# A change to a kernel

A Trainium2 kernel in raw Bass. Each change is traced through the code before it is run; then its result is given, and at the end why.

## The inputs

From the reference program:

~~~python
kernel_name = 'mk_gps_d1_gnn_r8_85d112'
~~~

The reference program's inputs, by name, type and shape:

~~~text
x: float32 [1250, 1024]
src: int32 [40000]
dst: int32 [40000]
L0_gnn_rms_w: float32 [1024]
L0_gnn_W_down: float32 [1024, 256]
L0_gnn_Wl: float32 [256, 256]
L0_gnn_Wr: float32 [256, 256]
L0_gnn_att: float32 [4, 64]
L0_gnn_W_up: float32 [256, 1024]
L0_mix_Wq: float32 [1024, 1024]
L0_mix_bq: float32 [1024]
L0_mix_Wk: float32 [1024, 1024]
L0_mix_bk: float32 [1024]
L0_mix_Wv: float32 [1024, 1024]
L0_mix_bv: float32 [1024]
L0_mix_Wo: float32 [1024, 1024]
L0_mix_bo: float32 [1024]
L0_ffn_gate_w: float32 [512, 1024]
L0_ffn_up_w: float32 [512, 1024]
L0_ffn_down_w: float32 [1024, 512]
L0_ffn_s_in: float32 [1]
L0_ffn_s_in_down: float32 [1]
~~~

## The kernel

This version passes the check below. Parts that the changes do not touch are left out, as marked.

~~~python
from contextlib import ExitStack
import concourse.bass as bass
from concourse import mybir
ALU = mybir.AluOpType
ACT = mybir.ActivationFunctionType
AX = mybir.AxisListType
F32 = mybir.dt.float32
I32 = mybir.dt.int32
BF16 = mybir.dt.bfloat16
F32R = mybir.dt.float32r
ds = bass.ds
N, D = 1250, 1024
E = 40000
HID, HEADS = 256, 4
DH = HID // HEADS
FF = 512
P = 128
KC = D // P
C = 125
NC = N // C
EC = E // C
TE = 128
# ... lines 23 to 29 stand in the diff
PANELS = D // P
TILES = [(0, 418), (418, 416), (834, 416)]
SLOTS = 5
AGG_SLOTS = 6
LB = 2
ROWS_SPLIT = slice(0, 112), slice(112, C)
PERJ = 10
NJ = (NG - 1) // PERJ
BIG = 1.0e30
PAD_DST = 4000.0
EXPM = 0x7F800000
SLOPE = 0.2
# ... lines 42 to 48 stand in the diff
    nc.gpsimd.dma_start(k.xb_rows[C * c:C * c + C, :], a["L0_mix_bo"].rearrange("(a f) -> a f", a=1).to_broadcast([C, D]),
                        accum_op=ALU.add).then_inc(k.s_xbo, 16)
# ... lines 51 to 53 left out
class Steps:
    def __init__(self, eng, sem):
        self.eng, self.sem, self.base, self.n = eng, sem, 0, 0
    def mark(self, ins):
        self.n += 1
        ins.then_inc(self.sem, 1)
        return self.base + self.n
    def wait(self, value=None):
        self.eng.wait_ge(self.sem, self.base + self.n if value is None else value)
    def do(self, ins):
        self.mark(ins)
        self.wait()
def allocate(nc, ctx):
    k = Tensors()
    def sb(name, shape, dt=F32):
        return ctx.enter_context(nc.sbuf_tensor(name, shape, dt))
    def at(tensor, size):
        return nc.sbuf_base - size
    k.src_list = nc.dram_tensor("src_list", (ROWS, TE), I32, kind="Internal").ap()
# ... lines 73 to 79 stand in the diff
    k.s_scat = ctx.enter_context(nc.semaphore("s_scat"))
    k.s_rows = ctx.enter_context(nc.semaphore("s_rows"))
    k.s_loc = [ctx.enter_context(nc.semaphore(f"s_loc{i}")) for i in range(2)]
    k.s_raw = [ctx.enter_context(nc.semaphore(f"s_raw{i}")) for i in range(2)]
    k.s_gath = [ctx.enter_context(nc.semaphore(f"s_gath{i}")) for i in range(SLOTS)]
    k.s_xb = ctx.enter_context(nc.semaphore("s_xb"))
    k.s_xbo = ctx.enter_context(nc.semaphore("s_xbo"))
    k.s_part = ctx.enter_context(nc.semaphore("s_part"))
    k.s_fin = ctx.enter_context(nc.semaphore("s_fin"))
    k.s_phi = [ctx.enter_context(nc.semaphore(f"s_phi{i}")) for i in range(2)]
    k.s_xin = [ctx.enter_context(nc.semaphore(f"s_xin{i}")) for i in range(2)]
# ... lines 91 to 97 left out
    k.gate_q = nc.alloc_sbuf_tensor_at("gate_q", [P, 2, KC, KC, FF // KC], BF16, offset=late_at)
    late_at += 4 * KC * FF
    k.down_q = nc.alloc_sbuf_tensor_at("down_q", [P, KC, FF // P, P], BF16, offset=late_at)
    late_at += 2 * KC * FF
    k.own_rows = nc.alloc_sbuf_tensor_at("own_rows", [C, NC, HID], F32, offset=late_at)
# ... lines 103 to 115 stand in the diff
    k.score = sb("score", [P, PB * P, HEADS])
    k.kv = sb("kv", [P, PANELS + 1, P])
    misc = k.misc = sb("misc", [P, HID + 2 * PB * P])
    k.misc_at = at(misc, 4 * (HID + 2 * PB * P))
    k.att_b = misc[:, 0:HID]
    k.key_t = misc[:, HID:HID + PB * P].rearrange("p (b e) -> p b e", b=PB)
# ... lines 122 to 125 left out
    k.part_iota = sb("part_iota", [P, 1])
    k.w_tile = k.score[:, :, :].rearrange("p (a i) h -> p a (i h)", a=3)
    return k
def allocate_late(nc, ctx, k):
# ... lines 130 to 135 stand in the diff
    k.w_up = ctx.enter_context(nc.sbuf_tensor("w_up", [P, 2, D], F32))
    k.fs = ctx.enter_context(nc.sbuf_tensor("fs", [P, 8], F32))
    k.phi_c = ctx.enter_context(nc.sbuf_tensor("phi_c", [P, 2, KC, C], F32))
    k.x_bo = ctx.enter_context(nc.sbuf_tensor("x_bo", [C, 2, D], F32))
PANEL_ITEMS = [(j, role) for j in range(PANELS) for role in range(3)]
PANEL_NAMES = "L0_mix_Wk", "L0_mix_Wv", "L0_mix_Wq"
# ... lines 142 to 151 stand in the diff
                 ).then_inc(k.s_raw[i % 2], 16)
def prepare(nc, a, k):
    ident, ident_b, xr_parts = k.ident, k.ident_b, k.xr_parts
    self_score, src_idx, dst_local, key_t, chunk_row, att_b = k.self_score, k.src_idx, k.dst_local, k.key_t, k.chunk_row, k.att_b
    kv, bias_qkv, part_iota, src_list, dst_list, xl_rows = k.kv, k.bias_qkv, k.part_iota, k.src_list, k.dst_list, k.xl_rows
    local_rows, chunk_list, x_hi, x_lo = k.local_rows, k.chunk_list, k.x_hi, k.x_lo
    with ExitStack() as ctx:
        def S(name, shape, dt=F32):
            return ctx.enter_context(nc.sbuf_tensor(name, shape, dt))
        def ps(name, shape, dt=F32, ctx=ctx):
            return ctx.enter_context(nc.psum_tensor(name, shape, dt))
        def sem(name, ctx=ctx):
            return ctx.enter_context(nc.semaphore(name))
        XB, BATCHES = 7, [(0, 2), (2, 5), (5, NC)]
# ... lines 166 to 172 stand in the diff
        wd_lo = nc.alloc_sbuf_tensor_at("wd_lo", [P, KC, HID], F32R, offset=wd_at)
# ... lines 174 to 176 left out
        columns = S("columns", [4 * KC, P])
        ones = S("ones", [P, P])
# ... lines 179 to 183 left out
        shift = S("shift", [C, NC])
        wla = S("wla", [P, 2, HEADS])
        xd = S("xd", [C, 2, HID])
        xd_t = S("xd_t", [P, 2, 2, C])
# ... lines 188 to 194 stand in the diff
        o.src_i = S("src_i", [C, EC], I32)
        o.next_i = S("next_i", [C, EC], I32)
        o.dst_f = S("dst_f", [C, EC])
# ... lines 198 to 204 left out
        o.count = k.parts[0:C, 0:N]
        o.base = k.parts[0:C, N:2 * N]
        o.first = k.parts[0:C, 2 * N:3 * N]
        o.hit = k.parts[0:C, 3 * N:4 * N]
# ... lines 209 to 231 stand in the diff
        ps_d = ps("ps_d", [P, 512], ctx=ctx)
# ... lines 233 to 239 stand in the diff
        s_ocon = sem("s_ocon", ctx)
# ... lines 241 to 252 left out
        s_const = sem("s_const", ctx)
# ... lines 254 to 269 left out
        s_xd = sem("s_xd", ctx)
# ... lines 271 to 275 left out
        s_hi = sem("s_hi", ctx)
        s_parts = sem("s_parts", ctx)
# ... lines 278 to 285 left out
        s_cnt = sem("s_cnt", ctx)
        s_cntp = sem("s_cntp", ctx)
        s_tile = sem("s_tile", ctx)
        s_rows = k.s_rows
        s_local = sem("s_local", ctx)
        s_lt = sem("s_lt", ctx)
# ... lines 292 to 297 stand in the diff
            @block.sync
            def _(sp):
                dst1 = a["dst"].rearrange("(a e) -> a e", a=1)
                def load_x(c):
                    for part in ROWS_SPLIT:
                        sp.dma_start(x_rows[part, c % XB, :], a["x"][C * c:C * c + C, :][part, :]).then_inc(s_x[c], 16)
                load_x(0)
                for part in ROWS_SPLIT:
                    sp.dma_start(o.dst_i[part, :], a["dst"].rearrange("(p t) -> p t", p=C)[part, :]).then_inc(s_dsti, 16)
                for part in (slice(0, 112), slice(112, C - 1)):
                    sp.dma_start(o.next_i[part, :], a["dst"][1:E - EC + 1].rearrange("(p t) -> p t", t=EC)[part, :]).then_inc(s_dsti, 16)
# ... lines 309 to 317 left out
                for name, lst in (("src", src_list), ("dst", dst_list)):
                    flat = lst.rearrange("r t -> (r t)")
                    sp.dma_start(flat[0:E].rearrange("(p t) -> p t", p=C), a[name].rearrange("(p t) -> p t", p=C)).then_inc(s_list, 16)
                sp.dma_start(o.src_i[:, :], a["src"].rearrange("(p t) -> p t", p=C)).then_inc(s_src, 16)
                sp.wait_ge(s_pad, 2)
                for i, lst in enumerate((src_list, dst_list)):
                    flat = lst.rearrange("(a r) t -> a (r t)", a=1)
                    sp.dma_start(flat[:, E:ROWS * TE].rearrange("a (n w) -> a n w", w=PAD),
                                 pad_i[:, i:i + 1, :].to_broadcast([1, (ROWS * TE - E) // PAD, PAD])).then_inc(s_list, 16)
                for c in range(XB, NC):
                    sp.wait_ge(s_tr, c - XB + 1)
                    load_x(c)
# ... lines 330 to 336 stand in the diff
                sp.wait_ge(s_tr, NC)
# ... lines 338 to 340 left out
                for c in range(NC):
                    sp.wait_ge(s_xlr, c + 1)
                    for part in ROWS_SPLIT:
                        sp.dma_start(xl_rows[C * c:C * c + C, :][part, :], xl_keep[part, c, :]).then_inc(s_store[c % 2], 16)
# ... lines 345 to 349 left out
            def _(pool):
# ... lines 351 to 354 left out
                g.do(nc.gpsimd.memset(ident[:, :], 0.0))
                g.do(nc.gpsimd.affine_select(out=ident[:, :], in_=ident[:, :], compare_op=ALU.not_equal, fill=1.0,
                                             base=0, pattern=[[-1, P]], channel_multiplier=1))
                nc.gpsimd.tensor_copy(ident_b[:, :], ident[:, :]).then_inc(s_const, 1)
# ... lines 359 to 367 stand in the diff
                pool.wait_ge(s_flag, 1)
                with pool.If(pool.value_load(o.unsorted[0:1, 0:1]) > 0):
                    nc.gpsimd.iota(o.node_row, pattern=[[1, N]], base=0, channel_multiplier=0,
                                   allow_small_or_imprecise_dtypes=True).then_inc(s_ocon, 1)
                    nc.gpsimd.memset(o.before[:, :], 1.0).then_inc(s_ocon, 1)
                    pool.wait_ge(s_ocon, 3)
                    nc.gpsimd.affine_select(out=o.before[:, :], in_=o.before[:, :], compare_op=ALU.is_gt, fill=0.0, base=0,
                                            pattern=[[1, C]], channel_multiplier=-1).then_inc(s_ocon, 1)
# ... lines 376 to 390 left out
                pool.wait_ge(s_tile, 1)
                pool.wait_ge(s_list, 64)
                for b in range(PB):
                    for rows, lst in ((rows_d, dst_list), (rows_s, src_list)):
                        nc.gpsimd.indirect_dma_start(
                            out=rows[:, b, :], out_offset=None, in_=lst,
# ... lines 397 to 403 stand in the diff
                pe.wait_ge(s_ocon, 1)
                pe.wait_ge(s_bad, 1)
                pe.matmul(ps_c[:, 0:1], o.one_c[:, :], o.bad[:, :], start=True, stop=True).then_inc(s_sum, 1)
                pe.wait_ge(s_flag, 1)
                with pe.If(pe.value_load(o.unsorted[0:1, 0:1]) > 0):
                    pe.wait_ge(s_ocon, 4)
                    pe.wait_ge(s_hist, 1)
                    for bank, lhs in enumerate((o.before, o.one_c)):
# ... lines 412 to 424 stand in the diff
                        pe.wait_ge(s_lo, c - 1)
                    for kk in range(KC):
                        t = pe.transpose(ps_t[:, c % 2, kk // 4, (kk % 4) * C:(kk % 4) * C + C],
                                         x_rows[:, c % XB, kk * P:(kk + 1) * P], ident[0:C, 0:C])
                    t.then_inc(s_tr, 1)
                def down(c):
                    pe.wait_ge(s_lo, c + 1)
                    if c == 0:
# ... lines 433 to 442 stand in the diff
                        pe.matmul(ps_down[c % 2][0:C, 0:HID], x_lo[:, kk, nodes], wd_hi[:, kk, :], start=False, stop=False)
                        t = pe.matmul(ps_down[c % 2][0:C, 0:HID], x_hi[:, kk, nodes], wd_lo[:, kk, :],
                                      start=False, stop=(kk == KC - 1))
                    t.then_inc(s_down, 1)
                def xd_transposes(c):
                    if c:
                        pe.wait_ge(s_xdts, c)
                    if c < NC:
                        pe.wait_ge(s_xd, c + 1)
# ... lines 452 to 459 left out
                def left_right(c):
# ... lines 461 to 464 left out
                        pe.wait_ge(s_wlr, 32)
# ... lines 466 to 473 stand in the diff
                        chunk_counts()
                    if i == NC + 2:
                        pe.wait_ge(s_local, 2)
# ... lines 477 to 482 left out
            def _(act):
                for i, name in enumerate(("L0_gnn_rms_w", "L0_mix_bq", "L0_mix_bk", "L0_mix_bv")):
                    act.dma_start(columns[KC * i:KC * (i + 1), :], a[name].rearrange("(k p) -> k p", p=P)).then_inc(s_col_in, 16)
                act.dma_start(att06[:, :], a["L0_gnn_att"].rearrange("(a h) d -> a (h d)", a=1).to_broadcast([P, HID])).then_inc(s_att_in, 16)
                def root(n, i):
                    cs = slice(*BATCHES[n])
                    act.wait_ge(s_sq, 2 * n + i + 1)
                    act.activation(sm[:, 2 * i + 1, cs], sm[:, 2 * i, cs], ACT.Sqrt).then_inc(s_root, 1)
                def copy_xt(c):
# ... lines 492 to 499 left out
                def high_down():
                    act.wait_ge(s_wd, KC)
                    act.activation(wd_hi[:, :, :], wd[:, :, :], ACT.Copy).then_inc(s_wdh, 1)
                def copy_xd(c):
# ... lines 504 to 509 left out
                    act.activation(xd[:, c % 2, :], ps_down[c % 2][0:C, 0:HID], ACT.Copy, scale=rn[:, c:c + 1]).then_inc(s_xd, 1)
                def copy_xdt(c):
# ... lines 512 to 519 left out
                def copy_lr(c):
                    act.wait_ge(s_lr, c + 1)
                    if c >= 2:
                        act.wait_ge(s_rowx, c - 1)
                        act.wait_ge(s_parts, c - 1)
# ... lines 525 to 531 stand in the diff
                normalise(1)
                root(0, 1)
                root(1, 0)
                copy_xt(0)
                act.wait_ge(s_shift, 2)
                normalise(2)
                copy_xt(1)
                normalise(3)
# ... lines 540 to 546 stand in the diff
                        root(2, 1)
                        normalise(5)
                    if 4 <= i and i + 2 < NC:
                        normalise(i + 2)
# ... lines 551 to 557 stand in the diff
            def _(v):
                oq = Steps(v, s_ov)
                q = Steps(v, s_v)
                def moments(n):
                    first, end = BATCHES[n]
# ... lines 563 to 566 left out
                    q.wait()
                    for c in range(first, end):
                        q.mark(v.bn_aggr(mean_var[:, c, :], stats[:, c, :, :].rearrange("p a b -> p (a b)")))
                    q.wait()
                    q.do(v.tensor_scalar(sm[:, 0, first:end], mean_var[:, first:end, 1], 1e-5, None, ALU.add))
                    v.sem_inc(s_sq, 1)
                def inv_root(n, i, dst):
                    cs = slice(*BATCHES[n])
# ... lines 575 to 580 left out
                def layer_scale(n):
# ... lines 582 to 588 left out
                    v.sem_inc(s_shift, 1)
                    v.sem_inc(s_sq, 1)
                def rms_scale(n):
                    inv_root(n, 1, rn)
                    v.sem_inc(s_rn, 1)
# ... lines 594 to 604 left out
                with v.If(v.value_load(o.unsorted[0:1, 0:1]) > 0):
# ... lines 606 to 613 left out
                    v.sem_inc(s_hist, 1)
# ... lines 615 to 618 left out
                    oq.wait()
# ... lines 620 to 623 left out
                    oq.wait()
# ... lines 625 to 633 left out
                def low_part(c):
                    v.wait_ge(s_xt, c + 1)
                    for h in range(2):
                        part = slice(4 * h, 4 * h + 4), slice(C * c, C * c + C)
                        t = v.tensor_tensor(x_lo[:, part[0], part[1]], ps_t[:, c % 2, h, 0:4 * C].rearrange("p (k n) -> p k n", k=4),
                                            x_hi[:, part[0], part[1]].bitcast(F32), ALU.subtract)
# ... lines 640 to 663 stand in the diff
                moments(1)
# ... lines 665 to 672 left out
                low_part(1)
# ... lines 674 to 688 stand in the diff
                for b in range(PB):
                    q.do(v.tensor_scalar(cmp9[:, :], bounds[:, 1, :], pair_iota[:, b:b + 1], None, ALU.is_le, ALU.add,
                                         accum_out=chunk_of[:, b:b + 1]))
# ... lines 692 to 700 stand in the diff
                q.do(v.tensor_scalar(att06[:, :], att06[:, :], (1.0 + SLOPE) / 2, None, ALU.mult))
                v.wait_ge(s_wlr, 32)
                for kk in range(2):
                    q.do(v.tensor_tensor(att_l[:, :], wlr[:, kk, 0:HID], att06[:, :], ALU.mult))
                    q.do(v.tensor_reduce(wla[:, kk, :], att_l[:, :].rearrange("p (a b) -> p a b", b=DH), AX.X, ALU.add))
                v.sem_inc(s_wla, 1)
# ... lines 707 to 725 left out
            a["L0_ffn_down_w"]]
# ... lines 727 to 733 stand in the diff
    ITEMS = PANEL_ITEMS
    NI, NTILE = len(ITEMS), 3 * len(ITEMS)
    GU = NG - 2
    UNITS = [KC * NTILE * g // GU for g in range(GU)] + [KC * NTILE] * 3
    GS = 5
# ... lines 739 to 758 left out
    with ExitStack() as ctx:
        def sb(name, shape, dt=F32):
            return ctx.enter_context(nc.sbuf_tensor("score_" + name, shape, dt))
        def ps(name, shape):
            return ctx.enter_context(nc.psum_tensor("score_" + name, shape, F32))
        def sem(name):
            return ctx.enter_context(nc.semaphore("score_" + name))
        early = sb("early", [P, 8 * KC * P // 4 + 2 * LB * GP * TE // 2])
# ... lines 767 to 775 stand in the diff
        k_t = sb("k_t", [P, N])
        v_t = sb("v_t", [P, N])
# ... lines 778 to 781 left out
        ps_x = ps("ps_x", [P, 2, 2, 512])
# ... lines 783 to 786 left out
        s_loc, s_raw = k.s_loc, k.s_raw
# ... lines 788 to 805 left out
        with nc.Block() as block:
            @block.sync
            def _(sp):
                sp.sem_clear(k.old_sems)
                def local(b):
                    sp.wait_ge(s_mt, LB * (b - 1))
# ... lines 812 to 846 left out
                for i in range(GS):
                    sp.wait_ge(s_kept[i], 16 * len(range(i, NG, GS)))
# ... lines 849 to 861 left out
            def _(pe):
                chunk_regs = [[pe.alloc_register(f"score_chunk{i}_{q}") for q in range(GP)] for i in range(2)]
# ... lines 864 to 881 stand in the diff
                        t, kk = m // KC, m % KC
                        i = t // 3
                        lo, width = TILES[t % 3]
# ... lines 885 to 894 left out
                def rows_of(n, what, j, i):
                    lo, count = BATCH[i]
# ... lines 897 to 911 left out
                cs = chunks_of(0)
                for g in range(LAST_G + 1):
# ... lines 914 to 928 left out
                    cs = following
# ... lines 930 to 936 stand in the diff
                    act.wait_ge(s_dist, g + 1)
                    act.activation(mask_t[:, g % 2, :], mask_t[:, g % 2, :].bitcast(F32), ACT.Relu, bias=1.0, scale=-1.0
# ... lines 939 to 942 left out
                def high(i):
# ... lines 944 to 946 left out
                    act.activation(w_hi[:, i % 2, :, :], w_raw[:, i % 2, :, :], ACT.Copy).then_inc(s_whi, 1)
                def out_tile(t):
                    j, role = ITEMS[t // 3]
                    lo, width = TILES[t % 3]
                    acc = ps_m[:, t % 3, 0:width]
                    act.wait_ge(s_mix, t + 1)
                    if role == ROLE_V:
                        if j:
                            act.wait_ge(s_t, t_index["v", j - 1, 2] + 1)
                        act.activation(v_t[:, lo:lo + width], acc, ACT.Identity, bias=bias_qkv[:, 2, j:j + 1]).then_inc(s_out, 1)
# ... lines 957 to 960 left out
                    if role == ROLE_K:
# ... lines 962 to 964 left out
                        act.activation(k_t[:, lo:lo + width], acc, ACT.Relu, bias=bias_qkv[:, 1, j:j + 1]).then_inc(s_out, 1)
                    else:
# ... lines 967 to 970 left out
                        act.activation(q_tile[:, qn % 3, 0:width], acc, ACT.Relu, bias=bias_qkv[:, 0, j:j + 1]).then_inc(s_out, 1)
# ... lines 972 to 1047 left out
def maxima(nc, a, k):
    key = k.key_t
    with ExitStack() as ctx:
        def sb(name, shape, dt=F32):
            return ctx.enter_context(nc.sbuf_tensor("max_" + name, shape, dt))
        def ps(name, shape):
            return ctx.enter_context(nc.psum_tensor("max_" + name, shape, F32))
        def sem(name):
            return ctx.enter_context(nc.semaphore("max_" + name))
# ... lines 1057 to 1064 left out
        same = sb("same", [P, PB, TE - 1])
        ends = sb("ends", [P, PB, 4, HEADS])
        in_parts = lambda name, n, at: nc.alloc_sbuf_tensor_at("max_" + name, [HEADS, n, PB * P], F32, offset=k.parts_at + 4 * PB * P * at)
        rows, on, cond = in_parts("rows", 4, 0), in_parts("on", 3, 4), in_parts("cond", 6, 7)
# ... lines 1069 to 1083 left out
        s_const = sem("s_const")
# ... lines 1085 to 1094 left out
        s_prob = sem("s_prob")
        flat = lambda t: t.rearrange("p a b -> p (a b)")
# ... lines 1097 to 1109 stand in the diff
                pool.wait_ge(s_wm, 1)
                nc.gpsimd.partition_all_reduce(k.w_scale[:, 0, :], k.w_scale[:, 1, :], P, bass.bass_isa.ReduceOp.max)
# ... lines 1112 to 1274 left out
        q.do(v.tensor_reduce(self.amax, self.blocks(x), AX.X, ALU.max, apply_absolute_value=True))
# ... lines 1276 to 1284 left out
        q.do(v.scalar_tensor_tensor(out=self.blocks(a), in0=self.blocks(x), scalar=scale_up, in1=self.wide(3),
                                    op0=ALU.mult, op1=ALU.mult))
# ... lines 1287 to 1299 left out
def aggregate(nc, a, k):
    w_rows = weight_rows(a)
    ident = k.ident
    ext_flat = k.ext[:, :, :].rearrange("p i w -> p (i w)")
    NW = 3 * NJ
    GS, OS = AGG_SLOTS, 4
    DQ = 2
# ... lines 1307 to 1312 left out
    with ExitStack() as ctx:
        def sb(name, shape, dt=F32):
            return ctx.enter_context(nc.sbuf_tensor("agg_" + name, shape, dt))
        def ps(name, shape):
            return ctx.enter_context(nc.psum_tensor("agg_" + name, shape, F32))
        def sem(name):
            return ctx.enter_context(nc.semaphore("agg_" + name))
# ... lines 1320 to 1327 left out
        zeros, node_iota = k.zeros, k.node_iota
# ... lines 1329 to 1361 left out
        with nc.Block() as block:
            @block.sync
            def _(sp):
# ... lines 1365 to 1391 left out
                for i, name in enumerate(("L0_ffn_s_in", "L0_ffn_s_in_down")):
                    sp.dma_start(k.fs[:, i:i + 1], a[name].rearrange("(a f) -> a f", a=1).to_broadcast([P, 1])).then_inc(k.s_fin, 16)
# ... lines 1394 to 1420 left out
            def _(pe):
                for b in range(6):
                    pe.matmul(ps_o[0:C, b, :], zeros[:, 0:C], zeros[:, :], start=True, stop=False, skip_group_check=True)
# ... lines 1424 to 1430 stand in the diff
                    pe.wait_ge(s_weigh, g + 1)
                    for q in range(GP):
# ... lines 1433 to 1453 left out
                def turn(n):
# ... lines 1455 to 1457 left out
                    pe.wait_ge(s_prod, m + 1)
# ... lines 1459 to 1464 stand in the diff
                        if g == TURN_AT[n]:
# ... lines 1466 to 1471 left out
                    cs = following
# ... lines 1473 to 1482 left out
            def _(act):
                def scale_rows(g):
                    act.wait_ge(s_load[g % GS], 16 * (g // GS + 1))
                    for q in range(DQ, GP):
                        for h in range(HEADS):
                            part = gath[:, g % GS, q, h * DH:(h + 1) * DH]
                            t = act.activation(part, part, ACT.Copy, scale=k.prob[:, g * GP + q, h:h + 1])
                    t.then_inc(s_scaled, 1)
                def out_piece(p):
# ... lines 1492 to 1494 left out
                    act.activation(piece[:, :], ps_y, ACT.Copy).then_inc(s_piece, 1)
                def out_tile(n):
                    kind, j = n // 8, n % 8
                    act.wait_ge(s_dense, n + 1)
                    if kind == 2:
                        act.activation(k.down_q[:, j, :, :], ps_w, ACT.Copy).then_inc(s_out, 1)
# ... lines 1501 to 1631 left out
        def sb(name, shape, dt=F32):
            return ctx.enter_context(nc.sbuf_tensor("fin_" + name, shape, dt))
        def ps(name, shape, dt=F32):
            return ctx.enter_context(nc.psum_tensor("fin_" + name, shape, dt))
        def sem(name):
            return ctx.enter_context(nc.semaphore("fin_" + name))
# ... lines 1638 to 1655 left out
        total, minus, spread, std, var, inv, newton, rstd, shift = (root[:, i:i + 1] for i in range(9))
# ... lines 1657 to 1881 left out
~~~

## The check

Each version is built for the chip and then run in the instruction-level simulator with its race detector on. The run must end, and the outputs must be finite and agree with the reference within bounds. A version can fail by a data race, a semaphore race, a deadlock, NaN or inf, wrong values, a read of memory that it has not written, or a refusal by the build. The simulator fills memory that was never written with NaN and refuses most reads of bytes that still belong to an earlier tile.

## Change 1, to the kernel above

~~~diff
--- before.py
+++ after.py
@@ -23,7 +23,9 @@
 NT = -(-E // TE)
 ROWS = NT + 3
 GP = 4
-NPAIR = -(-(NT + NC - 1) // GP) * GP
+NS, HALF = 2 * NC, 64
+START = [C * (i // 2) + HALF * (i % 2) for i in range(NS)]
+NPAIR = -(-(NT + NS - 1) // GP) * GP
 NG = NPAIR // GP
 PB = 3
 XW = HID + HEADS
@@ -42,7 +44,7 @@
 EXTW = 18
 BIASED = 6
 EARLY = [KC, 3, 3, 3, 3] + [0] * (NC - 5)
-assert NC * C == N and NJ * PERJ + 1 == NG and NPAIR <= PB * P
+assert NC * C == N and NJ == 8 and NPAIR <= PB * P
 class Tensors:
     pass
 def add_bias(nc, a, k, c):
@@ -73,7 +75,7 @@
     k.dst_list = nc.dram_tensor("dst_list", (ROWS, TE), I32, kind="Internal").ap()
     k.xl_rows = nc.dram_tensor("xl_rows", (N, XW), F32, kind="Internal").ap()
     k.local_rows = nc.dram_tensor("local_rows", (PB * P, TE), BF16, kind="Internal").ap()
-    k.chunk_list = nc.dram_tensor("chunk_list", (PB, P), I32, kind="Internal").ap()
+    k.chunk_list = nc.dram_tensor("chunk_list", (2 * PB, P), I32, kind="Internal").ap()
     k.edge_rows = nc.dram_tensor("edge_rows", (NG, P, GP * XW), F32, kind="Internal").ap()
     k.phi_rows = nc.dram_tensor("phi_rows", (PANELS, P, N), F32, kind="Internal").ap()
     k.xb_rows = nc.dram_tensor("xb_rows", (N, D), F32, kind="Internal").ap()
@@ -103,13 +105,15 @@
     assert late_at + 4 * NC * HID <= x_at + 8 * KC * N
     k.ident = sb("ident", [P, P])
     k.ident_b = sb("ident_b", [P, P], BF16)
-    width = max(NC * 2 * HID, NPAIR * EXTW)
+    width = max(NS * HID + 3 * HID, NPAIR * EXTW)
     parts = k.parts = sb("parts", [P, width])
     k.parts_at = at(parts, 4 * width)
     k.ext = nc.alloc_sbuf_tensor_at("ext", [P, NPAIR, EXTW], F32R, offset=at(parts, 4 * width))
     k.w_peak = nc.alloc_sbuf_tensor_at("w_peak", [P, 512], F32, offset=at(parts, 4 * width) + 4 * NC * 2 * HID)
     assert NC * 2 * HID + 512 <= width
-    k.xr_parts = parts[0:C, 0:NC * 2 * HID].bitcast(F32R).rearrange("p (c s w) -> p c s w", c=NC, s=2)
+    k.xr_parts = parts[:, 0:NS * HID].bitcast(F32R).rearrange("p (s w) -> p s w", s=NS)
+    k.xr_both = nc.alloc_sbuf_tensor_at("xr_both", [C, 2, HID], F32R, offset=k.parts_at + 4 * NS * HID)
+    k.shift = nc.alloc_sbuf_tensor_at("shift", [P, HID], F32R, offset=k.parts_at + 4 * NS * HID + 8 * HID)
     k.self_score = sb("self_score", [C, NC, HEADS])
     k.dst_local = sb("dst_local", [P, PB * P])
     k.chunk_row = sb("chunk_row", [1, PB * P], I32)
@@ -130,6 +134,8 @@
     k.s_load = [ctx.enter_context(nc.semaphore(f"s_load{i}")) for i in range(AGG_SLOTS)]
     k.agg_gath = ctx.enter_context(nc.sbuf_tensor("agg_gath", [P, AGG_SLOTS, GP, XW], F32))
     k.prob = ctx.enter_context(nc.sbuf_tensor("prob", [P, PB * P, HEADS], F32))
+    k.chunk_late = ctx.enter_context(nc.sbuf_tensor("chunk_late", [1, PB * P], I32))
+    k.s_chunk = ctx.enter_context(nc.semaphore("s_chunk"))
     k.node_iota = ctx.enter_context(nc.sbuf_tensor("node_iota", [P, C], F32))
     k.zeros = ctx.enter_context(nc.sbuf_tensor("zeros", [1, 512], BF16))
 def allocate_last(nc, ctx, k):
@@ -142,10 +148,9 @@
 def local_load(sp, k, b):
     groups = min(LB, NG - LB * b)
     flat = k.local_rows.rearrange("(a r) t -> a (r t)", a=1)
-    for part in ROWS_SPLIT:
-        sp.dma_start(k.local_bc[part, b % 2, 0:groups, :].rearrange("p g t -> p (g t)"),
-                     flat[:, LB * b * GP * TE:(LB * b + groups) * GP * TE].to_broadcast([part.stop - part.start, groups * GP * TE])
-                     ).then_inc(k.s_loc[b % 2], 16)
+    sp.dma_start(k.local_bc[:, b % 2, 0:groups, :].rearrange("p g t -> p (g t)"),
+                 flat[:, LB * b * GP * TE:(LB * b + groups) * GP * TE].to_broadcast([P, groups * GP * TE])
+                 ).then_inc(k.s_loc[b % 2], 16)
 def weight_load(sp, a, k, i):
     j, role = PANEL_ITEMS[i]
     sp.dma_start(k.w_raw[:, i % 2, :, :], a[PANEL_NAMES[role]].rearrange("(k p) o -> p k o", p=P)[:, :, j * P:(j + 1) * P]
@@ -166,7 +171,7 @@
         rows_at = -(-nc.sbuf_base // 32) * 32
         x_rows = S("x_rows", [C, XB, D])
         k.w_raw = nc.alloc_sbuf_tensor_at("w_raw", [P, 2, KC, P], F32, offset=rows_at)
-        k.local_bc = nc.alloc_sbuf_tensor_at("local_bc", [C, 2, LB, GP * TE], BF16, offset=rows_at + 8 * KC * P)
+        k.local_bc = nc.alloc_sbuf_tensor_at("local_bc", [P, 2, LB, GP * TE], BF16, offset=rows_at + 8 * KC * P)
         xl_keep = S("xl_keep", [C, NC, XW])
         wd_at = -(-nc.sbuf_base // 32) * 32
         wd = S("wd", [P, KC, HID])
@@ -188,7 +193,7 @@
         xr = S("xr", [C, 2, HID])
         att06 = S("att06", [P, HID])
         att_l = S("att_l", [P, HID])
-        zsum = S("zsum", [C, HID])
+        zsum = att_l[0:C, :]
         zred = S("zred", [C, HEADS])
         o = Tensors()
         o.dst_i = S("dst_i", [C, EC], I32)
@@ -209,23 +214,28 @@
         o.before = S("before", [C, C])
         o.one_c = S("one_c", [C, P])
         scratch = S("scratch", [C, EC])
-        counts = S("counts", [C, NC - 1])
-        bounds = S("bounds", [P, 2, NC - 1])
+        counts = S("counts", [C, NS - 1])
+        bounds = S("bounds", [P, 2, NS - 1])
         pair_iota = S("pair_iota", [P, PB])
         chunk_of = S("chunk_of", [P, PB])
-        chunk_125 = S("chunk_125", [P, PB])
-        cmp9 = S("cmp9", [P, NC - 1])
-        nine = S("nine", [P, NC - 1])
+        first_of = S("first_of", [P, PB])
+        chunk_c = S("chunk_c", [P, PB])
+        odd = S("odd", [P, PB])
+        place = S("place", [P, PB])
+        size_of = S("size_of", [P, PB])
+        cmp9 = S("cmp9", [P, NS - 1])
+        nine = S("nine", [P, NS - 1])
+        iota_64 = S("iota_64", [P, 1])
         tile_of = S("tile_of", [P, PB])
         tile_i = S("tile_i", [P, PB], I32)
-        chunk_i = S("chunk_i", [P, PB], I32)
+        chunk_i = S("chunk_i", [P, 2 * PB], I32)
         rows_d = S("rows_d", [P, PB, TE], I32)
         rows_s = S("rows_s", [P, PB, TE], I32)
         rows_df = S("rows_df", [P, PB, TE])
         rows_sf = S("rows_sf", [P, PB, TE])
         local_t = S("local_t", [P, PB, TE])
         local_b = S("local_b", [P, PB, TE], BF16)
-        valid = S("valid", [P, PB, TE])
+        valid = key_t
         PAD = 64
         pad_i = S("pad_i", [1, 2, PAD], I32)
         ps_t = ps("ps_t", [P, 2, 2, 512], ctx=ctx)
@@ -233,7 +243,7 @@
         ps_s = ps("ps_s", [P, 512], ctx=ctx)
         ps_lr = ps("ps_lr", [P, 512], ctx=ctx)
         ps_c = ps("ps_c", [P, 512], ctx=ctx)
-        ps_down = ps_d, ps_c
+        ps_down = ps_d, ps_d
         banks = [ps_t[0:C, 0, 0, :], ps_t[0:C, 0, 1, :], ps_t[0:C, 1, 0, :], ps_t[0:C, 1, 1, :], ps_d[0:C, :], ps_s[0:C, :]]
         o_ps = banks[0:3], banks[3:6]
         s_src = sem("s_src", ctx)
@@ -292,6 +302,8 @@
         s_col = sem("s_col", ctx)
         s_col_in = sem("s_col_in", ctx)
         s_lst = sem("s_lst", ctx)
+        s_tm = sem("s_tm", ctx)
+        s_tcp = sem("s_tcp", ctx)
         s_crow = sem("s_crow", ctx)
         k.old_sems = range(s_src.num, s_crow.num + 1)
         with nc.Block() as block:
@@ -330,7 +342,7 @@
                 sp.wait_ge(s_tile, 2)
                 sp.dma_start(chunk_list.rearrange("b p -> p b"), chunk_i[:, :], allow_slow_non_contiguous=True).then_inc(s_crow, 16)
                 sp.wait_ge(s_crow, 16)
-                sp.dma_start(chunk_row[:, :], chunk_list.rearrange("(a b) p -> a (b p)", a=1)).then_inc(s_crow, 16)
+                sp.dma_start(chunk_row[:, :], chunk_list[0:PB, :].rearrange("(a b) p -> a (b p)", a=1)).then_inc(s_crow, 16)
                 sp.wait_ge(s_local, 1)
                 sp.dma_start(local_rows.rearrange("(b p) t -> p b t", b=PB), local_b[:, :, :]).then_inc(s_crow, 16)
                 sp.wait_ge(s_crow, 48)
@@ -359,9 +371,14 @@
                 nc.gpsimd.memset(ones[:, :], 1.0).then_inc(s_const, 1)
                 nc.gpsimd.iota(pair_iota[:, :], pattern=[[P, PB]], base=0, channel_multiplier=1,
                                allow_small_or_imprecise_dtypes=True).then_inc(s_const, 1)
-                nc.gpsimd.iota(part_iota[:, :], pattern=[[1, 1]], base=0, channel_multiplier=-1,
-                               allow_small_or_imprecise_dtypes=True).then_inc(s_const, 1)
-                nc.gpsimd.iota(nine[:, :], pattern=[[1, NC - 1]], base=1, channel_multiplier=0,
+                g.do(nc.gpsimd.iota(part_iota[:, :], pattern=[[1, 1]], base=0, channel_multiplier=-1,
+                                    allow_small_or_imprecise_dtypes=True))
+                g.do(nc.gpsimd.tensor_scalar(iota_64[:, :], part_iota[:, :], 0.5 - HALF, float(HALF), ALU.is_le, ALU.mult))
+                nc.gpsimd.tensor_tensor(part_iota[:, :], part_iota[:, :], iota_64[:, :], ALU.add).then_inc(s_const, 1)
+                nc.gpsimd.tensor_scalar(k.shift[:, 0:HALF], ident[:, 0:HALF], 0.0, None, ALU.mult).then_inc(s_const, 1)
+                nc.gpsimd.tensor_copy(k.shift[:, HALF:HALF + P], ident[:, :]).then_inc(s_const, 1)
+                nc.gpsimd.tensor_scalar(k.shift[:, HALF + P:], ident[:, 0:HALF], 0.0, None, ALU.mult).then_inc(s_const, 1)
+                nc.gpsimd.iota(nine[:, :], pattern=[[1, NS - 1]], base=1, channel_multiplier=0,
                                allow_small_or_imprecise_dtypes=True).then_inc(s_const, 1)
                 nc.gpsimd.memset(kv[:, :, :], 0.0).then_inc(s_const, 1)
                 g = Steps(pool, s_now)
@@ -397,7 +414,7 @@
                             in_offset=bass.IndirectOffsetOnAxis(ap=tile_i[:, b:b + 1], axis=0)).then_inc(s_rows, 16)
                 for c in range(NC):
                     pool.wait_ge(s_hi, c + 1)
-                    nc.gpsimd.tensor_tensor(xr_parts[:, c, 1, :], xr[:, c % 2, :], xr_parts[:, c, 0, :].bitcast(F32),
+                    nc.gpsimd.tensor_tensor(k.xr_both[:, 1, :], xr[:, c % 2, :], k.xr_both[:, 0, :].bitcast(F32),
                                             ALU.subtract).then_inc(s_parts, 1)
             @block.tensor
             def _(pe):
@@ -412,13 +429,13 @@
                         for i, (lo, width) in enumerate(TILES):
                             m = pe.matmul(o_ps[bank][i][:, 0:width], lhs[:, 0:C], o.count[:, lo:lo + width], start=True, stop=True)
                     m.then_inc(s_base, 1)
-                pe.wait_ge(s_const, 6)
+                pe.wait_ge(s_const, 9)
                 pe.wait_ge(s_col_in, 64)
                 pe.transpose(ps_lr[:, 0:4 * KC], columns[:, :], ident[0:4 * KC, 0:4 * KC]).then_inc(s_col, 1)
                 pe.wait_ge(s_sorted, 1)
                 def chunk_counts():
                     pe.wait_ge(s_cnt, 1)
-                    pe.matmul(ps_c[:, 0:NC - 1], ones[0:C, :], counts[:, :], start=True, stop=True).then_inc(s_cntp, 1)
+                    pe.matmul(ps_c[:, 0:NS - 1], ones[0:C, :], counts[:, :], start=True, stop=True).then_inc(s_cntp, 1)
                 def transposes(c):
                     pe.wait_ge(s_norm, c + 1)
                     if c >= 2:
@@ -433,10 +450,8 @@
                         pe.wait_ge(s_wd, KC)
                         pe.wait_ge(s_wdh, 1)
                         pe.wait_ge(s_wdl, 1)
-                    if c == 1:
-                        pe.wait_ge(s_tile, 1)
-                    if c >= 2:
-                        pe.wait_ge(s_xd, c - 1)
+                    if c:
+                        pe.wait_ge(s_xd, c)
                     for kk in range(KC):
                         nodes = slice(C * c, C * c + C)
                         pe.matmul(ps_down[c % 2][0:C, 0:HID], x_hi[:, kk, nodes], wd_hi[:, kk, :], start=(kk == 0), stop=False)
@@ -466,8 +481,20 @@
                     for kk in range(2):
                         t = pe.matmul(ps_lr[0:C, :], xd_t[:, c % 2, kk, :], wlr[:, kk, :], start=(kk == 0), stop=(kk == 1))
                     t.then_inc(s_lr, 1)
-                for i in range(NC + 4):
-                    for lag, stage in ((0, transposes), (2, down), (3, xd_transposes), (4, left_right)):
+                def half_rows(c):
+                    pe.wait_ge(s_parts, c + 1)
+                    if c:
+                        pe.wait_ge(s_tcp, c)
+                    else:
+                        pe.wait_ge(s_tile, 1)
+                    for h, rows in enumerate((slice(0, HALF), slice(HALF, C))):
+                        for i in range(2):
+                            at = HALF * (1 + h - i)
+                            t = pe.matmul(ps_c[:, h * HID:(h + 1) * HID], k.shift[rows, at:at + P], k.xr_both[rows, i, :],
+                                          start=(i == 0), stop=(i == 1))
+                    t.then_inc(s_tm, 1)
+                for i in range(NC + 5):
+                    for lag, stage in ((0, transposes), (2, down), (3, xd_transposes), (5, half_rows), (4, left_right)):
                         if 0 <= i - lag < NC + (stage is xd_transposes):
                             stage(i - lag)
                     if i == 2:
@@ -525,7 +552,13 @@
                     act.activation(xl_keep[:, c, 0:HID], ps_lr[0:C, 0:HID], ACT.Copy)
                     act.activation(xr[:, c % 2, :], ps_lr[0:C, HID:], ACT.Copy).then_inc(s_xlr, 1)
                     act.wait_ge(s_xlr, c + 1)
-                    act.activation(xr_parts[:, c, 0, :], xr[:, c % 2, :], ACT.Copy).then_inc(s_hi, 1)
+                    if c:
+                        act.wait_ge(s_tm, c)
+                    act.activation(k.xr_both[:, 0, :], xr[:, c % 2, :], ACT.Copy).then_inc(s_hi, 1)
+                def copy_halves(c):
+                    act.wait_ge(s_tm, c + 1)
+                    act.activation(xr_parts[:, 2 * c:2 * c + 2, :].rearrange("p s w -> p (s w)"), ps_c[:, 0:2 * HID], ACT.Copy
+                                   ).then_inc(s_tcp, 1)
                 root(0, 0)
                 act.wait_ge(s_shift, 1)
                 normalise(0)
@@ -540,7 +573,7 @@
                 high_down()
                 root(1, 1)
                 normalise(4)
-                for i in range(2, NC + 4):
+                for i in range(2, NC + 5):
                     if i == 4:
                         root(2, 0)
                         act.wait_ge(s_shift, 3)
@@ -551,7 +584,7 @@
                     if i == 6:
                         flat = lambda t: t.rearrange("n d -> (n d)").rearrange("(r w) -> r w", w=1000)
                         act.dma_start(flat(k.xb_rows), flat(a["x"])).then_inc(k.s_xb, 16)
-                    for lag, stage in ((0, copy_xt), (2, copy_xd), (3, copy_xdt), (4, copy_lr)):
+                    for lag, stage in ((0, copy_xt), (2, copy_xd), (3, copy_xdt), (4, copy_lr), (5, copy_halves)):
                         if 0 <= i - lag < NC + (stage is copy_xdt):
                             stage(i - lag)
             @block.vector
@@ -640,24 +673,31 @@
                     t.then_inc(s_lo, 1)
                 def tables(c):
                     v.wait_ge(s_xlr, c + 1)
-                    q.do(v.tensor_tensor(zsum[:, :], xl_keep[:, c, 0:HID], xr[:, c % 2, :], ALU.add))
+                    q.do(v.tensor_tensor(zsum, xl_keep[:, c, 0:HID], xr[:, c % 2, :], ALU.add))
                     v.sem_inc(s_rowx, 1)
-                    q.do(v.scalar_tensor_tensor(out=zsum[:, :], in0=zsum[:, :], scalar=-1.0, in1=zsum[:, :], op0=ALU.mult, op1=ALU.max))
-                    q.do(v.tensor_tensor(zsum[:, :], zsum[:, :], att_b[0:C, :], ALU.mult))
-                    q.do(v.tensor_reduce(zred[:, :], zsum[:, :].rearrange("p (a b) -> p a b", b=DH), AX.X, ALU.add))
+                    q.do(v.scalar_tensor_tensor(out=zsum, in0=zsum, scalar=-1.0, in1=zsum, op0=ALU.mult, op1=ALU.max))
+                    q.do(v.tensor_tensor(zsum, zsum, att_b[0:C, :], ALU.mult))
+                    q.do(v.tensor_reduce(zred[:, :], zsum.rearrange("p (a b) -> p a b", b=DH), AX.X, ALU.add))
                     q.do(v.tensor_tensor(self_score[:, c, :], zred[:, :], xl_keep[:, c, HID:XW], ALU.add))
                 def pair_lists():
                     v.wait_ge(s_rows, 16 * 6)
                     q.mark(v.tensor_copy(rows_sf[:, :, :], rows_s[:, :, :]))
                     q.do(v.tensor_copy(rows_df[:, :, :], rows_d[:, :, :]))
                     for b in range(PB):
-                        q.mark(v.tensor_scalar(local_t[:, b, :], rows_df[:, b, :], chunk_125[:, b:b + 1], None, ALU.subtract))
+                        q.mark(v.tensor_scalar(local_t[:, b, :], rows_df[:, b, :], first_of[:, b:b + 1], None, ALU.subtract))
                     q.wait()
                     q.do(v.tensor_copy(local_b[:, :, :], local_t[:, :, :]))
-                    v.sem_inc(s_local, 2)
+                    v.sem_inc(s_local, 1)
                     q.do(v.tensor_scalar(valid[:, :, :], local_t[:, :, :], 0.0, None, ALU.is_ge))
-                    q.do(v.scalar_tensor_tensor(out=valid[:, :, :], in0=local_t[:, :, :], scalar=float(C), in1=valid[:, :, :],
-                                                op0=ALU.is_lt, op1=ALU.mult))
+                    for b in range(PB):
+                        q.mark(v.scalar_tensor_tensor(out=valid[:, b, :], in0=local_t[:, b, :], scalar=size_of[:, b:b + 1],
+                                                      in1=valid[:, b, :], op0=ALU.is_lt, op1=ALU.mult))
+                    q.wait()
+                    for b in range(PB):
+                        q.mark(v.scalar_tensor_tensor(out=local_t[:, b, :], in0=local_t[:, b, :], scalar=place[:, b:b + 1],
+                                                      in1=valid[:, b, :], op0=ALU.add, op1=ALU.mult))
+                    q.wait()
+                    v.sem_inc(s_local, 1)
                     q.do(v.scalar_tensor_tensor(out=key_t[:, :, :], in0=rows_df[:, :, :], scalar=1.0, in1=valid[:, :, :],
                                                 op0=ALU.add, op1=ALU.mult))
                 v.sem_inc(s_sorted, 1)
@@ -674,15 +714,18 @@
                 v.wait_ge(s_wdh, 1)
                 v.tensor_tensor(wd_lo[:, :, :], wd[:, :, :], wd_hi[:, :, :].bitcast(F32), ALU.subtract).then_inc(s_wdl, 1)
                 rms_scale(0)
-                for c in range(NC - 1):
-                    q.do(v.tensor_scalar(scratch[:, :], o.dst_f[:, :], float(C * (c + 1)), None, ALU.is_lt, ALU.add,
-                                         accum_out=counts[:, c:c + 1]))
-                v.sem_inc(s_cnt, 1)
+                def count(first, end):
+                    for i in range(first, end):
+                        q.do(v.tensor_scalar(scratch[:, :], o.dst_f[:, :], float(START[i + 1]), None, ALU.is_lt, ALU.add,
+                                             accum_out=counts[:, i:i + 1]))
+                count(0, NC)
                 low_part(2)
                 rms_scale(1)
+                count(NC, NS - 1)
+                v.sem_inc(s_cnt, 1)
                 v.wait_ge(s_cntp, 1)
-                v.wait_ge(s_const, 6)
-                q.do(v.tensor_scalar(bounds[:, 0, :], ps_c[:, 0:NC - 1], 1.0 / TE, 63.5 / TE, ALU.mult, ALU.subtract))
+                v.wait_ge(s_const, 9)
+                q.do(v.tensor_scalar(bounds[:, 0, :], ps_c[:, 0:NS - 1], 1.0 / TE, 63.5 / TE, ALU.mult, ALU.subtract))
                 q.do(v.tensor_scalar(bounds[:, 1, :], bounds[:, 0, :], 12582912.0, 12582912.0, ALU.add, ALU.subtract))
                 q.do(v.tensor_scalar(bounds[:, 0, :], bounds[:, 1, :], float(NT - 1), None, ALU.min))
                 q.do(v.tensor_tensor(bounds[:, 1, :], bounds[:, 0, :], nine[:, :], ALU.add))
@@ -692,9 +735,19 @@
                 q.do(v.tensor_tensor(tile_of[:, :], pair_iota[:, :], chunk_of[:, :], ALU.subtract))
                 q.do(v.tensor_scalar(tile_i[:, :], tile_of[:, :], float(ROWS - 1), None, ALU.min))
                 v.sem_inc(s_tile, 1)
-                q.do(v.tensor_copy(chunk_i[:, :], chunk_of[:, :]))
+                q.mark(v.tensor_copy(chunk_i[:, 0:PB], chunk_of[:, :]))
+                q.do(v.tensor_scalar(chunk_c[:, :], chunk_of[:, :], 0.5, 0.25, ALU.mult, ALU.subtract))
+                q.do(v.tensor_scalar(chunk_c[:, :], chunk_c[:, :], 12582912.0, 12582912.0, ALU.add, ALU.subtract))
+                q.do(v.tensor_copy(chunk_i[:, PB:], chunk_c[:, :]))
                 v.sem_inc(s_tile, 1)
-                q.do(v.tensor_scalar(chunk_125[:, :], chunk_of[:, :], float(C), None, ALU.mult))
+                q.do(v.scalar_tensor_tensor(out=odd[:, :], in0=chunk_c[:, :], scalar=-2.0, in1=chunk_of[:, :],
+                                            op0=ALU.mult, op1=ALU.add))
+                q.mark(v.tensor_scalar(first_of[:, :], chunk_c[:, :], float(C), None, ALU.mult))
+                q.mark(v.tensor_scalar(place[:, :], odd[:, :], float(HALF), 1.0, ALU.mult, ALU.add))
+                q.mark(v.tensor_scalar(size_of[:, :], odd[:, :], float(C - 2 * HALF), float(HALF), ALU.mult, ALU.add))
+                q.wait()
+                q.do(v.scalar_tensor_tensor(out=first_of[:, :], in0=odd[:, :], scalar=float(HALF), in1=first_of[:, :],
+                                            op0=ALU.mult, op1=ALU.add))
                 v.wait_ge(s_att_in, 16)
                 v.tensor_scalar(att_b[:, :], att06[:, :], (1.0 - SLOPE) / 2, None, ALU.mult).then_inc(s_att, 1)
                 v.wait_ge(s_att, 1)
@@ -727,7 +780,7 @@
 def score(nc, a, k):
     chunk_row, xr_parts, src_idx, xl_rows, local_rows = k.chunk_row, k.xr_parts, k.src_idx, k.xl_rows, k.local_rows
     x_hi, x_lo, kv, bias_qkv, att_b, ident = k.x_hi, k.x_lo, k.kv, k.bias_qkv, k.att_b, k.ident
-    xr_flat = xr_parts.rearrange("p c s w -> p (c s w)")
+    xr_flat = xr_parts.rearrange("p s w -> p (s w)")
     w_rows = weight_rows(a)
     BATCH = [(0, 4), (4, 4), (8, 2)]
     ROLE_K, ROLE_V, ROLE_Q = 0, 1, 2
@@ -767,9 +820,9 @@
         w_raw, local_bc = k.w_raw, k.local_bc
         gath = sb("gath", [P, GS, GP, XW])
         zb = sb("zb", [P, 2, GP * HID])
-        neg_iota = k.part_iota[0:C, :]
+        neg_iota = k.part_iota
         e16 = sb("e16", [P, GP * HEADS])
-        mask_t = sb("mask_t", [C, 2, GP * TE], F32R)
+        mask_t = sb("mask_t", [P, 2, GP * TE], F32R)
         w_hi = sb("w_hi", [P, 2, KC, P], F32R)
         w_lo = sb("w_lo", [P, 2, KC, P], F32R)
         e_tile = sb("e_tile", [P, TILES[0][1]])
@@ -864,18 +917,15 @@
                 def chunks_of(g):
                     regs = chunk_regs[g % 2]
                     pe.load(regs, chunk_row[0:1, g * GP:(g + 1) * GP])
-                    return [pe.snap(r, min_val=0, max_val=NC - 1) for r in regs]
+                    return [pe.snap(r, min_val=0, max_val=NS - 1) for r in regs]
                 def target_rows(g, cs):
                     u = g % 2
                     pe.wait_ge(s_mt, g + 1)
                     if g >= 2:
                         pe.wait_ge(s_z, g - 1)
                     for q in range(GP):
-                        for part in range(2):
-                            m = pe.matmul(ps_x[:, u, q // 2, (q % 2) * HID:(q % 2 + 1) * HID],
-                                          mask_t[:, u, q * TE:(q + 1) * TE],
-                                          xr_flat[:, ds(cs[q] * (2 * HID) + part * HID, HID)],
-                                          start=(part == 0), stop=(part == 1))
+                        m = pe.matmul(ps_x[:, u, q // 2, (q % 2) * HID:(q % 2 + 1) * HID],
+                                      mask_t[:, u, q * TE:(q + 1) * TE], xr_flat[:, ds(cs[q] * HID, HID)], start=True, stop=True)
                     m.then_inc(s_xr, 1)
                 def panel_units(first, last):
                     for m in range(first, last):
@@ -930,7 +980,7 @@
             @block.scalar
             def _(act):
                 def mask(g):
-                    act.wait_ge(s_loc[g // LB % 2], 32 * (g // LB // 2 + 1))
+                    act.wait_ge(s_loc[g // LB % 2], 16 * (g // LB // 2 + 1))
                     if g >= 2:
                         act.wait_ge(s_xr, g - 1)
                     act.activation(mask_t[:, g % 2, :], local_bc[:, g // LB % 2, g % LB, :], ACT.Abs, bias=neg_iota[:, :]).then_inc(s_dist, 1)
@@ -1097,13 +1147,14 @@
         with nc.Block() as block:
             @block.sync
             def _(sp):
+                sp.dma_start(k.chunk_late[:, :], k.chunk_list[PB:2 * PB, :].rearrange("(a b) p -> a (b p)", a=1)).then_inc(k.s_chunk, 16)
                 sp.wait_ge(s_mix, 4)
                 for g in range(AGG_SLOTS):
                     edge_load(sp, k, g)
             @block.gpsimd
             def _(pool):
                 nc.gpsimd.memset(k.score[:, NPAIR:, :], 0.0).then_inc(s_pad, 1)
-                nc.gpsimd.iota(k.node_iota[:, :], pattern=[[1, C]], base=0, channel_multiplier=0,
+                nc.gpsimd.iota(k.node_iota[:, :], pattern=[[1, C]], base=1, channel_multiplier=0,
                                allow_small_or_imprecise_dtypes=True).then_inc(s_const, 1)
                 nc.gpsimd.memset(k.zeros[:, :], 0.0).then_inc(s_const, 1)
                 pool.wait_ge(s_const, 2)
@@ -1424,7 +1475,7 @@
                 chunk_regs = [[pe.alloc_register(f"agg_chunk{i}_{q}") for q in range(GP)] for i in range(2)]
                 def chunks_of(g):
                     regs = chunk_regs[g % 2]
-                    pe.load(regs, k.chunk_row[0:1, g * GP:(g + 1) * GP])
+                    pe.load(regs, k.chunk_late[0:1, g * GP:(g + 1) * GP])
                     return [pe.snap(r, min_val=0, max_val=NC - 1) for r in regs]
                 def aggregate_group(g, cs):
                     pe.wait_ge(s_hot, g + 1)
@@ -1459,6 +1510,7 @@
                     for c in range(4):
                         t = pe.transpose(ps_w[:, c, :], xq[:, m % 2, lo + c * P:lo + (c + 1) * P], k.ident_b[:, :])
                     t.then_inc(s_dense, 1)
+                pe.wait_ge(k.s_chunk, 16)
                 cs = chunks_of(0)
                 for g in range(NG):
                     for n in range(NW):
~~~

### Trace

1. Hunks in order.
 - Constants: NS=20, HALF=64, START, NPAIR, and the assert.
 - `chunk_list` becomes 2*PB rows.
 - `parts` width, `xr_parts` as 128 partitions by 20 halves, `xr_both`, `shift`.
 - `chunk_late`, `s_chunk`. `local_load` and `local_bc` on 128 partitions, one DMA. `zsum` aliases `att_l`, `valid` aliases `key_t`.
 - Small tables of 19 columns. `ps_down` both `ps_d`. New `s_tm`, `s_tcp`. Pool constants.
 - PE `half_rows` on `ps_c`; ACT `copy_halves`; DVE counts and pair tables.
 - Score: one matmul per pair, `s_loc` multiple of 16. Maxima: `chunk_late` load, `node_iota` base 1. Aggregate: registers from `chunk_late`.

2. Sizes. NT=313, NT+19=332, so NPAIR=332, NG=83, NJ=82//10=8, and 332<=384. The last pair's tile is 331-19=312=NT-1. Loads of two groups: 42, the last with one group; `groups` handles it. The removed equality PERJ*NJ+1==NG would now be 81 against 83; how TURN_AT uses it is left out.

3. Does `parts` hold everything? Width is max(23*256=5888, 332*18=5976)=5976 floats. `xr_parts` is 0..5120, `xr_both` 5120..5632, `shift` 5632..5888. Of these, `w_peak` at 5120..5632 meets only `xr_both`, a prepare-phase buffer. The sort scratch ends at 4N=5000, below `shift`. The maxima views take 13*384=4992. Growth is 576 bytes a partition; the SBUF total cannot be formed.

4. `s_const`. Increments: ident_b, ones, pair_iota, part_iota, three shift pieces, nine, kv: 9. Both printed waits say 9. `g.do` on the iota and on `iota_64` orders the in-place add. Partition p>=64: -p<=-63.5 is true, giving 64-p; partition 63 stays -63. The bias is minus (p mod 64), as wanted.

5. `half_rows` arithmetic. `shift[n,j]` is 1 at j=64+n. h=0,i=0: at=64, row n goes to n. h=0,i=1: at=0, to n+64. h=1,i=0: at=128, row n to n-64. h=1,i=1: at=64, to n. So high parts land in 0..63 and low parts in 64..127. M=128 writes all partitions, with zeros in the three spare rows of an odd half, so no NaN reaches `xr_flat`. One score matmul then sums high and low, since mask rows n and n+64 are equal. Local 61..63 in an odd half meets zero rows.

6. Groups in `ps_c`: h=0 closes (start, then stop) before h=1's start clears the bank's bits, and nothing accumulates on h=0 afterwards. Sums survive.

7. Are the row tiles a hazard? Operands start at partitions 0 and 64, K is 64 and 61, all into bank `ps_c`. The Trainium skill's PSUM page says that two TensorE writes from different row tiles into one bank and quadrant can raise PSUM_COLLISION on the chip. No wait stands between h=0's last matmul and h=1's first. Matmuls do start and complete in program order, per the TensorE page, so the simulator's values are right. Whether its race detector models row tiles inside one engine's queue is not settled by the code. This stays open as the main risk.

8. `xr_both` ordering. ACT writes part 0 for c after `s_tm>=c`, meaning half_rows(c-1) finished. Pool writes part 1 after `s_hi>=c+1`. PE reads after `s_parts>=c+1`, which carries the `s_hi` order. `xr` reuse: `s_parts>=c-1` and `s_rowx>=c-1` for c>=2. Closed for c=0, 5, 9.

9. `ps_c` ordering. Counts: the matmul, then the DVE bounds read under `q.do`, then `s_tile` 1, which half_rows(0) waits for. Later trips wait `s_tcp>=c`, after `copy_halves(c-1)`. `down` left this bank, and on `ps_d` it waits `s_xd>=c`, the previous copy. The bank of the pair transposes at i==NC+2 is left out.

10. Deadlock early? `s_cnt` now follows low_part(2), which needs `s_xt` 3. PE runs transposes(2) and down(0) before `chunk_counts()` at i=2. ACT reaches copy_xt(2) first in its loop, and rms_scale(1) needs root(1,1), issued before that loop. No cycle. down(0) needs `s_lo` 1, the scaled wd and `wd_lo`, all earlier on DVE, and `wd_hi` from ACT's high_down, issued before that loop.

11. Deadlock in the middle? At i=5 PE runs half_rows(0) before left_right(1). It needs pool parts 0, whose `s_hi` comes from ACT i=4; Pool needs `s_tile` 1 and `s_list` 64, neither of which depends on i=5. ACT copy_lr(1) needs `s_lr` 2 and `s_tm` 1, both of PE i=5. half_rows(1) at i=6 needs copy_halves(0), at the end of ACT i=5.

12. Tail: PE at i=12 waits `s_local` 2 after half_rows(7) and left_right(8). ACT's copy_lr(8) needs nothing later. half_rows(9) and copy_halves(9) run at i=14; both loops end at NC+5. No new edge crosses the wait.

13. Pair tables. chunk_c=round(0.5x-0.25): 0,1 give 0; 2,3 give 1; 19 gives 9. odd=x-2*chunk_c. first_of=125*chunk_c+64*odd matches START. size=64-3*odd: 64 or 61. place=64*odd+1. Marks are followed by `q.wait()` before dependent reads.

14. `pair_lists`. `local_b` is copied before `local_t` is overwritten, and the sync store waits `s_local` 1. The second increment follows the masking, so a wait for 2 sees the final `local_t`. Valid lanes hold node+1, invalid hold 0, and `node_iota` starts at 1: consistent. `valid` over `key_t` has shape [P,3,128], used in place elementwise. Any other `dst_local` reader is left out.

15. `zsum` over `att_l`: printed uses are DVE steps under `q.do`.

16. Chunk lists. `chunk_i` [P,6] is complete before `s_tile` 2 and stored whole; rows 0:3 feed `chunk_row` (max 19, snap NS-1) and rows 3:6 feed `chunk_late` (max 9, snap NC-1). Its store is covered by `s_crow` 16 in the earlier block; PE waits `s_chunk` 16 before the first register load.

17. Score masks. One DMA of 128 partitions gives 16 per load, matching `16 * (g // LB // 2 + 1)`. `local_bc` is 4096 bytes after w_raw's 8192 inside x_rows' 28672. bf16 is exact for |local|<=256, and farther values stay far from 0..63.

18. Weighing. Values, counts and orders close in the printed lines. The riskiest access is `half_rows` writing `ps_c` from row tiles 0 and 64; engine order and `s_tcp`/`s_tm` close it except for the row-tile rule, which would appear as a bank conflict if checked. A pass is the likelier forecast.

Verdict before the run: it passes the check (chance of passing: 70 in 100).

### Result

The version failed with a data race.

~~~text
PsumBankConflict: PSUM bank conflict (core 0): PE WRITE(ps_c) and the earlier PE WRITE(ps_c) both use PSUM bank 7, partitions 0-31, and nothing orders them: the earlier instruction is PE instruction #161 and engine PE is only synchronized with PE instructions through #123. PSUM collision: two Tensor Engine matmuls from different row tiles (stationary operands at SBUF partitions 0 and 64, tiling mode 64x128) write the same PSUM bank quadrant (partitions 0-127 and 0-127) without ordering. The PE array runs different row tiles of one tiling mode concurrently; on trn2 this is NRT error 1004 (PSUM_COLLISION) at 4 or more fp32 columns per matmul and silently wrong sums at 1-2 columns.
Prior Instruction I-477 :  PE Matmult out=[dt.float32@ps_c_set:[[512, 128], [1, 256]]] in=[dt.float32r@xr_both_58_set+256:[[512, 64], [1, 256]], dt.float32r@shift_59_set:[[256, 64], [1, 128]]] start_tensor_calc=False stop_tensor_calc=True tile_size=(64, 128) tile_position=(0, 0) 
Current Instruction I-478 :  PE Matmult out=[dt.float32@ps_c_set+256:[[512, 128], [1, 256]]] in=[dt.float32r@xr_both_58_set+32768:[[512, 61], [1, 256]], dt.float32r@shift_59_set+16512:[[256, 61], [1, 128]]] start_tensor_calc=True stop_tensor_calc=False tile_size=(64, 128) tile_position=(64, 0) 
~~~

## Trying a fix

Step 7 found this. I-477 is `half_rows`' `h=0`, `i=1` matmul (PE #161, tile position (0, 0)); I-478 is `h=1`, `i=0`, at (64, 0). Both write `ps_c`, bank 7. PE is synchronized only through #123; I-478 must wait for I-477's completion.

~~~diff
--- before.py
+++ after.py
@@ -305,4 +305,5 @@
         s_tm = sem("s_tm", ctx)
         s_tcp = sem("s_tcp", ctx)
+        s_tmh = sem("s_tmh", ctx)
         s_crow = sem("s_crow", ctx)
         k.old_sems = range(s_src.num, s_crow.num + 1)
@@ -489,9 +490,11 @@
                         pe.wait_ge(s_tile, 1)
                     for h, rows in enumerate((slice(0, HALF), slice(HALF, C))):
+                        if h:
+                            pe.wait_ge(s_tmh, c + 1)
                         for i in range(2):
                             at = HALF * (1 + h - i)
                             t = pe.matmul(ps_c[:, h * HID:(h + 1) * HID], k.shift[rows, at:at + P], k.xr_both[rows, i, :],
                                           start=(i == 0), stop=(i == 1))
-                    t.then_inc(s_tm, 1)
+                        t.then_inc((s_tmh, s_tm)[h], 1)
                 for i in range(NC + 5):
                     for lag, stage in ((0, transposes), (2, down), (3, xd_transposes), (5, half_rows), (4, left_right)):
~~~

The last matmul of `h=0` now raises `s_tmh`, and PE waits for `c + 1` before `h=1`, so the row tiles are ordered. `s_tm` still rises once per chunk; across chunks `s_tm` and `s_tcp` order `ps_c`. The wait concerns an earlier PE matmul and cannot deadlock. `s_tmh` lies inside `k.old_sems`. One more semaphore, the SBUF total and faults after this early stop in left-out lines remain the risks. Chance of passing: 77 in 100.

The patched version passed the check.

The pass confirms that `s_tmh` orders the two row tiles, and the new semaphore and waits build and finish; it was not run on a chip. The patch cures the fault and keeps the change whole. The printed lines show no other such pair.

## Why change 1 failed

The deciding rule is in the Trainium skill's PSUM page and in the message: matmuls of different row tiles may run at once, and software has to keep them from writing one bank and quadrant together. Disjoint columns do not help. Before the change the matmuls of `down` into `ps_c` used all 128 contraction rows, one row tile, so queue order was enough. On a chip, 256 columns per matmul would bring the error.

The trace in hindsight. Step 7 found the exact pair, named the PSUM rule and noted that no wait stands between the two matmuls. It then leaned on "Matmuls do start and complete in program order" and "so the simulator's values are right", and left open whether the race detector models row tiles. The check counts a PSUM bank conflict as a data race. The PSUM page gives the row-tile case as measured for two TensorE writes, so queue order was no answer, and the slices in `half_rows` settled it before the run.

Step 18 claims too much where it says that orders close in the printed lines. Its next sentence excepts the row-tile rule, and that exception was the fault: `s_tcp` is waited on before the four matmuls and `s_tm` is incremented after them, so neither orders `h=0` against `h=1`. Step 6's "Sums survive" needed the same missing order, which the patched version supplies with `s_tmh`. The forecast of a pass weighed a rule already found as if it depended on the tool.

To carry over. When a change slices a matmul's contraction rows so that operands start at different SBUF partitions such as 0 and 64, check whether matmuls of different row tiles, consecutive or not, write the same PSUM bank and quadrant with no wait that orders them. Program order on the TensorE queue does not order different row tiles of one tiling mode, even at disjoint columns.
